# A change to a kernel

A Trainium2 kernel in raw Bass. Each change is traced through the code before it is run; then its result is given, and at the end why.

## The kernel

This version passes the check below. Parts that the changes do not touch are left out, as marked.

~~~python
from contextlib import ExitStack, contextmanager
import numpy as np
import concourse.bass as bass
from concourse import mybir
F32 = mybir.dt.float32
BF16 = mybir.dt.bfloat16
F16 = mybir.dt.float16
F32R = mybir.dt.float32r
I32 = mybir.dt.int32
I16 = mybir.dt.int16
FP8 = mybir.dt.float8e4
ALU = mybir.AluOpType
# ... lines 13 to 15 left out
P = 128
# ... lines 17 to 19 left out
H = 16
HD = D // H
# ... lines 22 to 24 left out
CH = 512
HALF = S // 2
KQ = HD * 3
KM = KQ + 2
ROWS = P // 2
# ... lines 30 to 32 left out
Q_SCALE = HD ** -0.5
# ... lines 34 to 39 left out
FIRST_SEMAPHORE, PHASE_SEMAPHORES = 142, 56
# ... lines 41 to 44 left out
def phase(nc):
    number = nc.next_id()
    turns = PHASES_SO_FAR[id(nc)] = PHASES_SO_FAR.get(id(nc), 0) + 1
    first = FIRST_SEMAPHORE + PHASE_SEMAPHORES * (turns % 2)
    sems = []
    def sem(name):
        assert len(sems) < PHASE_SEMAPHORES
        sems.append(nc.alloc_semaphore(name=f"{name}_{number}", num=first + len(sems)))
        return sems[-1]
# ... lines 54 to 58 left out
    def __init__(self, eng, sem, start=0):
        self.eng, self.sem, self.n = eng, sem, start
# ... lines 61 to 64 left out
def attention_phase(nc, e, keys, causal, masked, loads, query, key, value, ahead, projection, normed, eps, kept=None,
                    masks_ahead=False, select=False, later=(), prefetch=(), layer=0, scale_next=None, reach_of=None):
    k_tiles = tiles(keys, P)
    nk = len(k_tiles)
    slots = []
    for kt, (a, n) in enumerate(k_tiles):
        for half in range(2):
            first = max(0, a - half * HALF) if causal else 0
            if first < HALF:
                slots.append((kt, n, half, first, causal and a // HALF == half, half == 1))
    ns = len(slots)
    units = []
    for t in range(NT):
        cut = tiles((t + 1) * P, CH) if causal else tiles(keys, -(-keys // -(-keys // CH)))
        units += [(t, i, a, w, causal and a + w == (t + 1) * P) for i, (a, w) in enumerate(cut)]
    nu = len(units)
    pieces_max = max(u[1] for u in units) + 1
    M_BANKS, S_FIRST, O_BANK, P_SLOTS = 3, 3, 7, 4
    FRONT = 4
    work = [(job, dst, o, a, n) for o in range(NC) for job, length, dst in ((query, S, e.qd), (key, keys, e.kd))
            for a, n in tiles(length, CH)]
    n_first = len(work) // NC
    turned_front = work[0][0][0] is None
    led = 0 if turned_front else 2
    last_wide = max(i for i, job in enumerate(work) if job[-1] == CH)
    front = ([("cut", i) for i in range(last_wide)] + [("value", t) for t in range(led)]
             + [("cut", i) for i in range(last_wide, len(work))] + [("value", t) for t in range(led, nk)])
    place = {item: f for f, item in enumerate(front)}
    width = [HALF - slot[3] for slot in slots]
    lead = (0.46 if masks_ahead else 0.36 if causal else 0.28 if not masked else 0.21) * sum(width)
    turn = max(n for n in range(ns) if sum(width[n + 1:ns - 2]) >= lead)
    ring = list(range(turn + 1, ns)) + list(range(turn + 1))
    share, passed = {}, 0
    for n in ring:
        passed += width[n]
        share[n] = nu * passed // sum(width)
    before = {n: share[ring[i - 1]] if i else 0 for i, n in enumerate(ring)}
    early_units = share[ns - 1]
    with ExitStack() as held, phase(nc) as sem:
        number = nc.next_id()
        slots_memory = held.enter_context(nc.sbuf_tensor(f"parts_{number}", [P, NC * S + NC * D + 2 * P], F32))[:, :]
        parts = slots_memory[:, S:S + SLOTS * CH].bitcast(F16).rearrange("p (i s n) -> p i s n", i=SLOTS, s=2)
        stacks = [held.enter_context(nc.sbuf_tensor(f"stack{i}_{number}", [P, 2 * S], F16))[:, :] for i in range(3)]
        ks, qs = [m[:, 0:S] for m in stacks], [m[:, S:2 * S] for m in stacks]
        max_chain, max_out, max_in = sem("max_chain"), sem("max_out"), sem("max_in")
# ... lines 110 to 115 stand in the diff
        loaded = sem("loaded") if loads else None
        units_in = sem("units_in")
        if reach_of is not None:
            reach_in, reaches, scale_chain = sem("reach_in"), sem("reaches"), sem("scale_chain")
        stored = [sem(f"stored{i}") for i in range(SLOTS)]
        o_out = [sem(f"o_out{i}") for i in range(2)]
        later_in = sem("later_in") if later else None
        pads_set = sem("pads_set") if keys % P else None
        diagonal_set = sem("diagonal_set") if causal else None
        sums_in, rec_made, rec_out, scaled = sem("sums_in"), sem("rec_made"), sem("rec_out"), sem("scaled")
        rec_in = [sem(f"rec_in{c}") for c in range(NC)]
# ... lines 127 to 134 left out
        if select:
            selected = sem("selected")
        v_weights, v_source, v_bias = value
        O_PS = e.ps[:, O_BANK, :]
# ... lines 139 to 141 left out
        at += NC * D
        sums = [slots_memory[:, at + c * P:at + c * P + P] for c in range(NC)]
        last_row, shift = sums[0], e.shift
        rec = [stacks[1 + c].bitcast(F32) for c in range(NC)]
        rows_of, heads_of = (P, P - HD), (slice(0, 8), slice(8, H - 1))
        residual = e.x_nat if kept is None else kept
        PAIR_BANKS = (1, 2, 3, 4, 5, 6, O_BANK, 0)
        OPENED = 4
        of_O = e.osb[(H - 1) % 2]
        def out_bank(t):
            return e.ps[:, PAIR_BANKS[t // 2], (t % 2) * D:(t % 2) * D + D]
        def total(t):
            return out_bank(t) if t < 2 * OPENED else residual[:, t, :]
        MAX_STEPS = 5
        def S_PS(g):
            first = S_FIRST + 2 * (g % 2)
            return e.ps[:, first:first + 2, :].rearrange("p a b -> p (a b)")
        def front_bank(item):
            return e.ps[:, S_FIRST + place[item] % FRONT, :]
        def store(eng, i):
            job, dst, o, a, n = work[i]
            eng.wait_ge(high, i + 1)
            eng.wait_ge(low, i + 1)
            eng.dma_start(dst[8 * o:8 * o + 8, :, :, a:a + n].rearrange("h d s t -> (h d) s t"),
                          parts[:, i % SLOTS, :, 0:n]).then_inc(stored[i % SLOTS], 16)
        def stored_until(eng, count):
            for j in range(SLOTS):
                eng.wait_ge(stored[j], 16 * len(range(j, count, SLOTS)))
        def quarter(j, rows=32):
            return slice(32 * j, 32 * j + rows)
        def group_rows(stack, g, row, rows):
            return stack[g * ROWS + row:g * ROWS + row + rows, :]
        def place_last(eng, half, some):
            eng.wait_ge(last_scaled, 2 * half + 2)
            eng.wait_ge(scaled, 2 * NC)
            two = slice(2 * half, 2 * half + 2)
            for j in some:
                eng.dma_start(heads_out[1][7:P:8, :].rearrange("d (b j c) -> d b j c", j=4, c=P)[:, two, j, :],
                              of_O[quarter(j, HD), :].rearrange("d (b c) -> d b c", c=P)[:, two, :]).then_inc(last_in[half], 16)
        with nc.Block() as block:
            @block.sync
            def _(sp):
                def load(h):
# ... lines 185 to 187 left out
                    if h >= 3:
                        sp.wait_ge(s_ready, (h - 2) * ns)
                    for row, (k_part, q_part) in zip(range(0, KQ, HD), ((0, 0), (0, 1), (1, 0))):
                        for g in range(2):
                            sp.dma_start(group_rows(ks[b], g, row, HD)[:, 0:keys], e.kd[h, :, k_part, 0:keys]).then_inc(stack_in[b], 16)
                            sp.dma_start(group_rows(qs[b], g, row, HD), e.qd[h, :, q_part, :]).then_inc(stack_in[b], 16)
# ... lines 194 to 207 left out
                def keep_out(h):
                    sp.wait_ge(o_copied, h + 1)
                    src = e.osb[h % 2]
                    sp.dma_start(e.sd[h].rearrange("(b j c) -> j b c", j=4, c=P),
                                 src[HD:P:32, :].rearrange("j (b c) -> j b c", c=P)).then_inc(o_out[h % 2], 16)
                    for j in range(4):
                        sp.dma_start(heads_out[h // 8][h % 8:P:8, :].rearrange("d (b j c) -> d b j c", j=4, c=P)[:, :, j, :],
                                     src[quarter(j, HD), :].rearrange("d (b c) -> d b c", c=P)).then_inc(o_out[h % 2], 16)
# ... lines 216 to 226 left out
                def load_inverse(c):
                    sp.wait_ge(rec_out, 16 * (c + 1))
                    sp.wait_ge(s_ready, (14 + c) * ns)
                    for a in range(0, S, HALF):
                        src = e.rd[8 * c:8 * c + 8, a:a + HALF].unsqueeze(0).broadcast_to([HD, 8, HALF])
# ... lines 232 to 236 left out
                if reach_of is not None:
# ... lines 238 to 246 left out
                if reach_of is not None:
# ... lines 248 to 251 left out
                for c in range(NC):
                    sp.dma_start(w_out[:, c, :], projection[c * P:(c + 1) * P].rearrange("(h d) o -> d h o", d=HD)).then_inc(o_weights_in, 16)
                place_max(0)
                for h in range(H):
                    if h + 2 < H:
# ... lines 257 to 261 left out
                    if h + 1 < H:
# ... lines 263 to 268 left out
                    elif h == 11:
# ... lines 270 to 278 left out
                sp.wait_ge(pv_done, H * nk)
                if masks_ahead:
                    sp.wait_ge(mask_chain, 4 * NT + 8 * NT2)
                first = 0 if scale_next is None else 4
                for dst, src in prefetch[:first]:
                    sp.dma_start(dst, src).then_inc(weights_in, 16)
                for dst, src in prefetch[first:]:
                    sp.dma_start(dst, src).then_inc(fetched, 16)
                if first:
                    sp.wait_ge(weights_in, 16 * first)
                if prefetch:
                    sp.wait_ge(fetched, 16 * len(prefetch[first:]))
            @block.gpsimd
            def _(pool):
                for i in range(1, len(work), 2):
                    store(pool, i)
                if reach_of is not None:
# ... lines 296 to 298 left out
                if v_bias:
                    if loads:
                        pool.wait_ge(loaded, 16 * len(loads))
                    shift = e.bv_row.rearrange("p (h d) -> p h d", h=H)
                    for t, (a, n) in enumerate(k_tiles):
                        pool.wait_ge(v_kept, t + 1)
                        nc.gpsimd.tensor_tensor(e.values[0:n, t, :, 0:HD], e.values[0:n, t, :, 0:HD],
# ... lines 306 to 308 left out
                if not select:
                    pool.wait_ge(exp_done, 1)
                    for t in range(NT):
                        add_bias(t)
                if masks_ahead:
# ... lines 314 to 316 left out
                    for t in range(NT):
                        wide = tiles(S2, -(-S2 // 4))
                        pieces += [("mask", t, P, wide[0:2]), ("mask", t, P, wide[2:4])]
                        if t < NT2:
                            wide = tiles(S, CH)
# ... lines 322 to 324 left out
                    def fetch(i):
                        name, t, rows, cut = pieces[i]
                        start, end = cut[0][0], cut[-1][0] + cut[-1][1]
                        if i >= 2:
                            pool.wait_ge(mask_chain, read_by[i - 2])
                        nc.gpsimd.dma_start(stages[i % 2].bitcast(I32)[0:rows, 0:end - start],
                                            e.d[name][t * P:t * P + rows, start:end]).then_inc(mask_in[i % 2], 16)
                    fetch(0)
                    for i, (name, t, rows, cut) in enumerate(pieces):
# ... lines 334 to 336 left out
                        for a, n in cut:
                            stage = stages[i % 2][0:rows, a - cut[0][0]:a - cut[0][0] + n]
# ... lines 339 to 341 left out
                            else:
                                chain.link(nc.gpsimd.tensor_scalar(stage, stage.bitcast(I32), 0.0, None, ALU.is_equal))
                                chain.link(nc.gpsimd.tensor_copy(e.mask_one[0:rows, t, a:a + n], stage, saturate=False))
                        read_by.append(chain.n)
                if select:
                    for h in range(H):
                        for n, (kt, rows, half, first, diagonal, last) in enumerate(slots):
                            if diagonal:
                                pool.wait_ge(exp_done, h * ns + n + 1)
                                crossed = e.prob[(h * nk + kt) % P_SLOTS][:, kt * P:(kt + 1) * P]
                                nc.gpsimd.affine_select(crossed, crossed, [[1, P]], ALU.is_ge, 0.0, base=0,
                                                        channel_multiplier=-1).then_inc(selected, 1)
                        for t in range(2 * h, min(2 * h + 2, NT)):
                            add_bias(t)
                if scale_next is not None:
# ... lines 357 to 359 left out
            def _(act):
                def copy_out(h):
                    act.wait_ge(pv_done, (h + 1) * nk)
                    if h >= 2:
                        act.wait_ge(o_out[h % 2], 80 * (h // 2))
                    nc.scalar.activation(e.osb[h % 2], O_PS, ACT.Copy).then_inc(o_copied, 1)
                def cut_high(i):
# ... lines 367 to 370 left out
                    nc.scalar.activation(parts[:, i % SLOTS, 0, 0:n], front_bank(("cut", i))[:, 0:n], ACT.Identity,
                                         bias=0.0 if bias is None else bias[:, o:o + 1]).then_inc(high, 1)
                if loads:
                    act.wait_ge(loaded, 16 * len(loads))
                for kind, i in front:
                    if kind == "cut":
                        cut_high(i)
                    else:
                        n = k_tiles[i][1]
                        act.wait_ge(front_made, place[kind, i] + 1)
                        source = front_bank((kind, i))[0:n, 0:D].rearrange("p (h d) -> p h d", h=H)
                        nc.scalar.activation(e.values[0:n, i, :, 0:HD], source, ACT.Copy).then_inc(v_kept, 1)
                for h in range(H):
                    for n, (kt, rows, half, first, diagonal, last) in enumerate(slots):
                        g = h * ns + n
                        tile = h * nk + kt
                        act.wait_ge(s_ready, g + 1)
                        if tile >= P_SLOTS:
                            act.wait_ge(pv_done, tile - P_SLOTS + 1)
                        nc.scalar.activation(e.prob[tile % P_SLOTS][0:rows, half * HALF + first:(half + 1) * HALF],
                                             S_PS(g)[0:rows, first:HALF], ACT.Exp,
                                             scale=e.exp_scale[0:rows, layer:layer + 1]).then_inc(exp_done, 1)
                        if n == 0 and h:
                            copy_out(h - 1)
                copy_out(H - 1)
                nc.scalar.activation(e.std, e.eps5.broadcast_to([P, NT]), ACT.Sqrt).then_inc(rooted, 1)
                act.wait_ge(rooted, 1)
                for half in range(2):
                    place_last(act, half, (2, 3))
                for g in range(NT // 4):
                    four = slice(4 * g, 4 * g + 4)
                    act.wait_ge(measured, g + 1)
                    nc.scalar.activation(e.std[:, four], e.mv[:, four, 1], ACT.Sqrt, bias=eps).then_inc(rooted, 1)
                    if kept is not None and g < OPENED // 2:
                        for t in range(4 * g, 4 * g + 4, 2):
                            both = e.ps[:, PAIR_BANKS[t // 2], :].rearrange("p (t c) -> p t c", t=2)
                            nc.scalar.activation(kept[:, t:t + 2, :], both, ACT.Copy)
# ... lines 408 to 411 left out
                    if g:
                        act.wait_ge(turned_back, 2 * g - 1)
                        nc.scalar.activation(e.xT[:, 0, (g - 1) * CH:g * CH], e.ps[:, PAIR_BANKS[2 * g - 2], :], ACT.Copy)
                act.wait_ge(turned_back, 2 * g + 1)
                nc.scalar.activation(e.xT[:, 0, g * CH:(g + 1) * CH], e.ps[:, PAIR_BANKS[2 * g], :], ACT.Copy)
            @block.tensor
            def _(pe):
# ... lines 419 to 422 left out
                def made(kind, i):
                    bank_free(place[kind, i])
                    bank = front_bank((kind, i))
                    (w, bias, src), dst, o, a, n = work[i]
                    if w is None:
                        for t in range(n // P):
                            at, place_of = bank[:, t * P:(t + 1) * P], a // P + t
                            rows = slice(place_of * 2 * D + src * D + o * P, place_of * 2 * D + src * D + (o + 1) * P)
                            nc.tensor.matmul(at, e.rot_own[:, rows], e.ident, start=True, stop=False)
                            last = nc.tensor.matmul(at, e.rot_added[:, 2 * place_of + src, :], e.ident, start=False, stop=True)
                    else:
                        for c in range(NC):
                            last = nc.tensor.matmul(bank[:, 0:n], w[:, c, o * P:(o + 1) * P],
                                                    src[:, c, a:a + n], start=(c == 0), stop=(c == NC - 1))
                    last.then_inc(front_made, 1)
                def value_part(t, c):
                    (a, n), bank = k_tiles[t], front_bank(("value", t))
                    if c == 0:
                        bank_free(place["value", t])
                    part = nc.tensor.matmul(bank[0:n, 0:D], v_source[:, c, a:a + n], v_weights[:, c, :],
# ... lines 443 to 456 stand in the diff
                                                ks[b][rows, a:a + w], start=True, stop=True)
                    last.then_inc(unit_ready, 1)
                def scores(h, n):
                    kt, rows, half, first, diagonal, _ = slots[n]
                    diagonal = diagonal and not select
                    g, b = h * ns + n, h % 3
                    if n == 0:
                        pe.wait_ge(max_in, 32 * (h + 1))
                    if g >= 2:
                        pe.wait_ge(exp_done, g - 1)
                    groups = -(-rows // 32)
                    for bank in range(2):
                        lo, hi = max(first, bank * CH), (bank + 1) * CH
                        if lo >= hi:
                            continue
                        crossed = diagonal and lo == first
                        at = bank * ROWS
                        for j in range(groups):
                            last = nc.tensor.matmul(S_PS(g)[quarter(j), lo:hi], ks[b][at:at + KM, kt * P + 32 * j:kt * P + 32 * j + 32],
                                                    qs[b][at:at + KM, half * HALF + lo:half * HALF + hi],
                                                    start=True, stop=not (crossed or masked))
                        if crossed:
                            for j in range(groups):
                                own = at + 32 * (j % 2)
                                last = nc.tensor.matmul(S_PS(g)[quarter(j), lo:lo + P], e.ident16[at:at + ROWS, own:own + 32],
                                                        e.lower16[at:at + ROWS, j // 2, :], start=False, stop=True)
                    if not masked:
                        last.then_inc(s_ready, 1)
                def mask_scores(h, n):
                    kt, rows, half, first, diagonal, _ = slots[n]
                    g = h * ns + n
                    for bank in range(2):
                        lo, hi = bank * CH, (bank + 1) * CH
                        for j in range(-(-rows // 32)):
                            last = nc.tensor.matmul(S_PS(g)[quarter(j), lo:hi], e.big16[0:rows, quarter(j)],
# ... lines 492 to 516 stand in the diff
                    for i in range(2):
                        add_heads(t + i, 0)
                def add_heads(t, c):
                    opens, closes = t >= 2 * OPENED and c == 0, c == NC - 1 and (t >= 2 * OPENED or t % 2 == 1)
                    return nc.tensor.matmul(out_bank(t), heads_out[c][:, t * P:(t + 1) * P], w_out[:, c, :],
                                            start=opens, stop=closes)
                def turn_back(g):
                    pe.wait_ge(normed_sem, 4 * g + 4)
                    for c in range(NC):
                        bank = e.ps[:, PAIR_BANKS[2 * g + c], :]
                        for i in range(4):
                            last = nc.tensor.transpose(bank[:, i * P:(i + 1) * P], normed[:, 4 * g + i, c * P:(c + 1) * P], e.ident)
# ... lines 529 to 539 left out
                all_units, first_values = nu + early_units, NC * (FRONT if causal else 6)
# ... lines 541 to 543 left out
                    valued += 1
                for u in range(all_units):
                    unit(u // nu, u % nu)
                    due = (NC * nk - first_values) * (u + 1) // all_units if causal else NC * ((u + 1) // 3)
                    while valued < min(NC * nk, first_values + due):
                        value_part(valued // NC, valued % NC)
                        valued += 1
                pe.wait_ge(v_kept, nk)
                pe.wait_ge(low, len(work))
                pe.wait_ge(parts_set, 4)
                pe.wait_ge(units_in, 32 * 3)
                for n in range(2):
# ... lines 556 to 578 stand in the diff
                pe.wait_ge(scaled, NC)
                open_totals(0)
                pe.wait_ge(o_copied, H)
                pe.wait_ge(parts_set, 6)
                nc.tensor.matmul(e.ps[:, 0, :], last_row, of_O, start=True, stop=True).then_inc(sums_spread, 1)
                pe.wait_ge(exp_done, H * ns)
                for t in range(2, 2 * OPENED, 2):
                    open_totals(t)
                pe.wait_ge(scaled, 2 * NC)
                pe.wait_ge(last_in[0], 16 * 4)
                for t in range(2 * OPENED):
                    add_heads(t, 1).then_inc(summed, 1)
# ... lines 591 to 601 left out
            def _(dve):
                def cut_low(i):
                    (w, bias, src), dst, o, a, n = work[i]
                    bank = front_bank(("cut", i))[:, 0:n]
                    dve.wait_ge(high, i + 1)
                    if bias is None:
                        nc.vector.tensor_tensor(parts[:, i % SLOTS, 1, 0:n], bank, parts[:, i % SLOTS, 0, 0:n],
                                                ALU.subtract).then_inc(low, 1)
                    else:
                        nc.vector.scalar_tensor_tensor(out=parts[:, i % SLOTS, 1, 0:n], in0=bank, scalar=bias[:, o:o + 1],
                                                       in1=parts[:, i % SLOTS, 0, 0:n], op0=ALU.add,
                                                       op1=ALU.subtract).then_inc(low, 1)
                def unit(h, u):
                    t, piece, a, w, diagonal = units[u]
                    g = h * nu + u
                    dve.wait_ge(unit_ready, g + 1)
                    src = e.ps[:, g % M_BANKS, 0:w]
                    dst = e.mpart[h % 2][:, t, piece:piece + 1]
                    if diagonal:
                        if g >= 3:
                            dve.wait_ge(unit_used, g - 2)
                        nc.vector.tensor_tensor_reduce(out=e.scrap[:, t % 3, 0:w], in0=src, in1=e.scrap[:, 3, CH - w:CH],
                                                       scale=1.0, scalar=-3.0e38, op0=ALU.add, op1=ALU.max,
                                                       accum_out=dst).then_inc(unit_used, 1)
                    elif masked:
                        if g >= 4:
                            dve.wait_ge(unit_used, g - 3)
                        nc.vector.tensor_tensor_reduce(out=e.scrap[:, g % 4, 0:w], in0=src, in1=e.mask_add[:, t, a:a + w],
                                                       scale=1.0, scalar=-3.0e38, op0=ALU.add, op1=ALU.max,
                                                       accum_out=dst).then_inc(unit_used, 1)
                    else:
                        nc.vector.tensor_reduce(dst, src, AX, ALU.max).then_inc(unit_used, 1)
                def finish_max(h, step):
# ... lines 635 to 642 left out
                    elif step == 2:
                        made = nc.vector.tensor_scalar(high, e.mrest, MAX_UNITS[1] / MAX_UNITS[0], None, ALU.mult)
                    elif step == 3:
                        made = nc.vector.scalar_tensor_tensor(out=low, in0=high, scalar=-MAX_UNITS[0] / MAX_UNITS[1], in1=e.mrest,
                                                              op0=ALU.mult, op1=ALU.add)
                    elif step == 4:
# ... lines 649 to 657 left out
                def scale_ahead():
# ... lines 659 to 661 left out
                    product, bias = (e.reach[:, a:a + 6].rearrange("p (k i) -> p k i", k=2) for a in (2, 8))
                    chain.link(nc.vector.tensor_tensor(e.reach[:, 0:1], e.reach[:, 0:1], e.reach[:, 1:2], ALU.max))
                    of_ctx = product[:, 1, 0:3:2]
                    chain.link(nc.vector.tensor_scalar(of_ctx, of_ctx, e.reach[:, 0:1], None, ALU.mult))
                    chain.link(nc.vector.scalar_tensor_tensor(out=bounds, in0=product, scalar=float(D), in1=bias,
# ... lines 667 to 678 left out
                def invert_last(b):
                    if b == 0:
                        dve.wait_ge(sums_spread, 1)
                    turn = e.scrap_last[:, b * P:(b + 1) * P]
                    nc.vector.reciprocal(turn, e.ps[:, 0, chunks[b]]).then_inc(inverted, 1)
                    dve.wait_ge(inverted, b + 1)
                    nc.vector.tensor_tensor(of_O[:, chunks[b]], of_O[:, chunks[b]], turn, ALU.mult).then_inc(last_scaled, 1)
# ... lines 686 to 696 left out
                def centre_of(g):
                    four = slice(4 * g, 4 * g + 4)
# ... lines 699 to 703 left out
                def keep_turned(g):
                    dve.wait_ge(turned_back, 2 * g + 2)
                    nc.vector.tensor_copy(e.xT[:, 1, g * CH:(g + 1) * CH], e.ps[:, PAIR_BANKS[2 * g + 1], :])
                if keys % P:
                    for b in range(3):
                        nc.vector.memset(ks[b][:, keys:nk * P], 1.0).then_inc(pads_set, 1)
                for m in e.mpart:
                    nc.vector.memset(m, -3.0e38).then_inc(parts_set, 1)
                nc.vector.memset(e.values[:, :, :, HD], 1.0).then_inc(parts_set, 1)
                nc.vector.memset(O_PS, 0.0).then_inc(parts_set, 1)
                if causal:
                    nc.vector.memset(e.scrap[:, 3, 0:CH - P], 0.0).then_inc(diagonal_set, 1)
                    nc.vector.tensor_copy(e.scrap[:, 3, CH - P:], e.upper16).then_inc(diagonal_set, 1)
                if loads:
                    dve.wait_ge(loaded, 16 * len(loads))
                for i in range(len(work)):
                    cut_low(i)
                    if reach_of is not None and i in (5, 7):
                        reach((i - 5) // 2)
                dve.wait_ge(parts_set, 4)
                if causal:
                    dve.wait_ge(diagonal_set, 2)
                for u in range(nu):
                    unit(0, u)
                for h in range(1, H):
                    for u in range(nu):
                        if u < MAX_STEPS:
                            finish_max(h - 1, u)
                        unit(h, u)
                        if h == 1 and u == MAX_STEPS and reach_of is not None:
# ... lines 734 to 737 left out
                for step in range(MAX_STEPS):
                    finish_max(H - 1, step)
                scale(0)
                nc.vector.tensor_copy(last_row.rearrange("p (j r) -> p j r", j=4),
                                      e.ident.rearrange("p (j r) -> p j r", j=4)[:, :, HD:HD + 1].broadcast_to([P, 4, P // 4])).then_inc(parts_set, 1)
                invert(1)
                scale(1)
                chunks = [slice(b * P, (b + 1) * P) for b in range(4)]
# ... lines 746 to 766 left out
def scale_weights(nc, e, number):
    for i, bias in enumerate((e.bq_col, e.bk_col)):
        weights, factor = e.w_a[:, :, i * D:(i + 1) * D], e.down[:, i, number:number + 1]
        nc.gpsimd.tensor_scalar(weights, weights, factor, None, ALU.mult)
        nc.gpsimd.tensor_scalar(bias, bias, factor, None, ALU.mult)
def rope_phase(nc, e, more, arena_end, product_names, bias_names):
    G = 4
    N = G * 2 * H
    groups = NT // G
    ROW = G * 2 * D
    with phase(nc) as sem, nc.sbuf_tensor(f"turning_{nc.next_id()}", [P, 4 * ROW + 4 * P], F32) as turning:
        w_in, small_in, later_in, whole = sem("w_in"), sem("small_in"), sem("later_in"), sem("whole")
# ... lines 779 to 788 left out
        later += [(wide[:, i * P:(i + 1) * P], e.d[n]) for i, n in enumerate(("masked", "upper"))]
        later += [(wide[g * ROWS:(g + 1) * ROWS, 2 * P:].rearrange("p (k c) -> p k c", k=2),
                   e.d["lower"].rearrange("(k p) c -> p k c", k=2)) for g in range(2)]
        later += more
        per_head = e.w_a.rearrange("p k (r d) -> p (k r) d", d=HD)
# ... lines 794 to 797 left out
        def ps_rows(g):
            return e.ps[:, (g % 2) * G:(g % 2) * G + G, :].rearrange("p t (r d) -> p (t r) d", d=HD)
        def heads(ap, g):
            return ap[:, g * ROW:(g + 1) * ROW].rearrange("p (r h d) -> p r h d", h=H, d=HD)
        def table(ap, g, dims):
            rows = ap.rearrange("p t a d -> p (t a) d")[:, 2 * G * g:2 * G * (g + 1), dims]
            return rows.unsqueeze(2).broadcast_to([P, 2 * G, H, dims.stop - dims.start])
        low, high = slice(0, HD // 2), slice(HD // 2, HD)
        factors = e.factors
        with nc.Block() as block:
            @block.sync
            def _(sp):
                for i, name in enumerate(("L0_attn_Wq", "L0_attn_Wk")):
                    sp.dma_start(e.w_a[:, :, i * D:(i + 1) * D], e.d[name].rearrange("(k p) o -> p k o", p=P)).then_inc(w_in, 16)
                for g, (a, n) in enumerate(tiles(S, CH)):
# ... lines 813 to 822 left out
                for i in range(2):
                    sp.dma_start(e.units[i:i + 1].rearrange("o (k n) -> o k n", k=4),
                                 unit_row[:, i, :].unsqueeze(1).broadcast_to([1, 4, CH])).then_inc(later_in, 16)
                sp.wait_ge(later_in, 16 * (len(later) + 2))
            @block.tensor
            def _(pe):
                pe.wait_ge(centred, 1)
                for g in range(groups):
# ... lines 831 to 833 left out
                    for i in range(G):
                        t = g * G + i
                        for c in range(NC):
                            last = nc.tensor.matmul(e.ps[:, (g % 2) * G + i, :], e.xT[:, c, t * P:(t + 1) * P],
# ... lines 838 to 840 left out
            def _(act):
# ... lines 842 to 845 left out
                act.wait_ge(whole, 1)
                for g in range(groups):
# ... lines 848 to 854 left out
                    nc.scalar.activation(e.r_std[g % 2], e.r_var[g % 2], ACT.Sqrt, bias=e.eps5, scale=1.0 / HD).then_inc(rooted, 1)
                    if g == 1:
                        act.wait_ge(tables, 2)
                        for half in range(2):
                            some = slice(half * NT, (half + 1) * NT)
                            added = e.rot_const.rearrange("p t a d -> p (t a) d")[:, some].unsqueeze(2).broadcast_to([P, NT, P // HD, HD])
                            nc.scalar.activation(e.rot_added.rearrange("p r (h d) -> p r h d", d=HD)[:, some], added, ACT.Copy)
            @block.gpsimd
            def _(pool):
                chain = Chain(pool, table_chain)
                pool.wait_ge(small_in, 16 * (2 + len(small)))
                shape = [P, NT, 2, HD]
                def by_token(ap, dims=slice(0, HD)):
# ... lines 868 to 870 left out
                def turned(out, factors):
# ... lines 872 to 876 left out
                turned(e.rot_sin, e.gamma_s).then_inc(tables, 1)
                nc.gpsimd.tensor_tensor(e.rot_const, by_token(e.rope_cos), by_dim(e.beta_s), ALU.mult)
                chain.link(turned(e.rot_part, e.beta_s))
                nc.gpsimd.tensor_tensor(e.rot_const, e.rot_const, e.rot_part, ALU.add).then_inc(tables, 1)
            @block.vector
            def _(dve):
                nc.vector.memset(e.ones_row, 1.0)
                nc.vector.memset(e.eps5, 1e-5)
                nc.vector.memset(e.eps10, 1e-10).then_inc(whole, 1)
# ... lines 886 to 888 left out
                nc.vector.tensor_reduce(e.r_inv[0][:, 0:NC * 2 * H], per_head, AX, ALU.add).then_inc(inverse, 1)
                dve.wait_ge(inverse, 1)
                nc.vector.scalar_tensor_tensor(out=per_head, in0=e.r_inv[0][:, 0:NC * 2 * H].unsqueeze(2).broadcast_to([P, NC * 2 * H, HD]),
                                               scalar=-1.0 / HD, in1=per_head, op0=ALU.mult, op1=ALU.add).then_inc(centred, 1)
# ... lines 893 to 900 left out
                first = e.bounds[:, 0, 0:1]
                dve.wait_ge(small_in, 16 * (2 + len(small)))
                scales.link(nc.vector.tensor_reduce(first, factors, AX, ALU.max, apply_absolute_value=True))
                to_powers(nc, scales, first, e.up[:, 0, 0:1], e.down[:, 0, 0:1], 8.0 * 2.0 / TOP)
# ... lines 905 to 907 left out
                def measure(g):
# ... lines 909 to 911 left out
                    nc.vector.tensor_reduce(e.r_var[g % 2], square[g % 2].rearrange("p (r d) -> p r d", d=HD), AX,
                                            ALU.add).then_inc(spread, 1)
                def scale(g):
# ... lines 915 to 922 left out
                    nc.vector.tensor_tensor(y[g % 2].rearrange("p (r d) -> p r d", d=HD), ps_rows(g),
                                            e.r_inv[g % 2].unsqueeze(2).broadcast_to([P, N, HD]), ALU.mult).then_inc(scaled, 1)
                def rotate(g):
# ... lines 926 to 928 left out
                    own, pairs = heads(y[g % 2], 0), y[g % 2].rearrange("p (r h d two) -> p r h d two", h=H, d=HD // 2, two=2)
                    nc.vector.tensor_tensor(heads(e.rot_own, g), own, table(e.rot_cos, g, slice(0, HD)), ALU.mult).then_inc(rotated, 1)
# ... lines 931 to 934 left out
                    some = slice(g * ROW, (g + 1) * ROW)
                    nc.vector.tensor_tensor(e.rot_own[:, some], e.rot_own[:, some], e.rot_other[:, some], ALU.add)
# ... lines 937 to 947 left out
def fp8_phase(nc, e, prefetch, scale_next):
    groups = NT // 4
    with phase(nc) as sem:
# ... lines 951 to 953 left out
        made, used, totalled, turned, kept_act, kept_dve = (sem(n) for n in (
            "made", "used", "totalled", "turned", "kept_act", "kept_dve"))
# ... lines 956 to 960 left out
        pairs += [[(e.xT[:, c, a:a + n], e.xq[:, c, a:a + n], 0) for c in range(NC)] for a, n in tiles(S, CH)]
        normed = (e.x_nat, e.cn)
        def product_bank(t):
            return e.ps[:, t % 2, 0:D]
        def total_bank(p):
            return e.ps[:, 2 + p % 4, :]
        def total(k, t):
            return e.x_nat[:, t, :] if k else total_bank(t // 2)[:, (t % 2) * D:(t % 2) * D + D]
        def turn_bank(g, c):
            return e.ps[:, (6 if g % 2 == 0 else 0) + c, :]
        def rounded(p):
            return e.rounded_pairs[:, (p % 4) * 2 * D:(p % 4 + 1) * 2 * D]
        with nc.Block() as block:
            @block.sync
            def _(sp):
# ... lines 976 to 984 left out
            def _(pool):
# ... lines 986 to 990 left out
            def _(pe):
# ... lines 992 to 1009 left out
                def turn(g):
# ... lines 1011 to 1014 left out
                    for c in range(NC):
# ... lines 1016 to 1018 left out
                        last.then_inc(turned, 1)
# ... lines 1020 to 1022 left out
                for g in range(groups):
                    turn(g)
            @block.scalar
            def _(act):
                def root(k, g):
                    four = slice(4 * g, 4 * g + 4)
# ... lines 1029 to 1035 left out
                def keep(g):
                    act.wait_ge(turned, 2 * g + 1)
                    nc.scalar.activation(e.xT[:, 0, g * CH:(g + 1) * CH], turn_bank(g, 0), ACT.Copy).then_inc(kept_act, 1)
# ... lines 1039 to 1048 left out
            def _(dve):
# ... lines 1050 to 1097 left out
                def centre_of(k, g):
                    four = slice(4 * g, 4 * g + 4)
# ... lines 1100 to 1104 left out
                def keep(g):
                    dve.wait_ge(turned, 2 * g + 2)
                    nc.vector.tensor_copy(e.xT[:, 1, g * CH:(g + 1) * CH], turn_bank(g, 1)).then_inc(kept_dve, 1)
# ... lines 1108 to 1136 left out
def mlp_phase(nc, e, eps, prefetch, scale_next):
    nf = FF // P
    with phase(nc) as sem:
# ... lines 1140 to 1142 left out
        normed_sem, turned, kept_act, kept_dve, fetched = (sem(n) for n in (
            "normed", "turned", "kept_act", "kept_dve", "fetched"))
        weights_in = sem("weights_in")
        with nc.Block() as block:
            chunks = tiles(S, CH)
            def turn_bank(g, c):
                return e.ps[:, 2 * (g % 2) + c, :]
            @block.sync
            def _(sp):
# ... lines 1152 to 1158 left out
            def _(pool):
                chain = Chain(pool, ahead_chain)
                for t in range(NT):
                    chain.link(nc.gpsimd.tensor_tensor(e.x_nat[:, t, :], e.x_nat[:, t, :], e.middle[:, t, :], ALU.add))
# ... lines 1163 to 1166 left out
            def _(pe):
                def up(i, a):
                    for f in range(nf):
# ... lines 1170 to 1172 left out
                        for c in range(NC):
                            last = nc.tensor.matmul(e.ps[:, g % 4, :], e.w_fc[:, c, f * P:(f + 1) * P],
                                                    e.xT[:, c, a:a + CH], start=(c == 0), stop=(c == NC - 1))
                        last.then_inc(up_ready, 1)
                def down(i):
                    pe.wait_ge(act_done, (i + 1) * nf)
                    for t in range(4):
# ... lines 1180 to 1182 left out
                        for f in range(nf):
                            last = nc.tensor.matmul(e.ps[:, 4 + g % 4, 0:D], e.hT[i % 2][:, f, t * P:(t + 1) * P],
                                                    e.w_mp[:, f, :], start=(f == 0), stop=(f == nf - 1))
                        last.then_inc(down_ready, 1)
                def turn(g):
# ... lines 1188 to 1191 left out
                    for c in range(NC):
# ... lines 1193 to 1195 left out
                        last.then_inc(turned, 1)
# ... lines 1197 to 1206 left out
            def _(act):
# ... lines 1208 to 1216 left out
                def keep(g):
                    act.wait_ge(turned, 2 * g + 1)
                    nc.scalar.activation(e.xT[:, 0, g * CH:(g + 1) * CH], turn_bank(g, 0), ACT.Copy).then_inc(kept_act, 1)
# ... lines 1220 to 1239 left out
            def _(dve):
                def measure(g, some):
                    for t in range(4 * g + some.start, 4 * g + some.stop):
                        dve.wait_ge(down_ready, t + 1)
                        dve.wait_ge(ahead, t + 1)
                        nc.vector.tensor_tensor(e.x_nat[:, t, :], e.ps[:, 4 + t % 4, 0:D], e.x_nat[:, t, :], ALU.add).then_inc(added, 1)
# ... lines 1246 to 1258 left out
                def keep(g):
                    dve.wait_ge(turned, 2 * g + 2)
                    nc.vector.tensor_copy(e.xT[:, 1, g * CH:(g + 1) * CH], turn_bank(g, 1)).then_inc(kept_dve, 1)
# ... lines 1262 to 1278 left out
def moe_phase(nc, e):
# ... lines 1280 to 1284 left out
    with phase(nc) as sem, nc.sbuf_tensor(f"w2_{nc.next_id()}", [P, E * ni * D], F32) as w2_memory, \
# ... lines 1286 to 1315 left out
        with nc.Block() as block:
            shape3, shape4 = [P, NT, E], [P, NT, E, E]
            @block.sync
            def _(sp):
# ... lines 1320 to 1349 left out
            def _(pool):
# ... lines 1351 to 1377 left out
            def _(pe):
# ... lines 1379 to 1430 left out
                def pair_up(i, which, start, ready):
                    bank = (a_bank, b_bank)[which](i)
# ... lines 1433 to 1494 left out
            def _(act):
# ... lines 1496 to 1500 left out
                def keep_x(i):
                    act.wait_ge(x_turned, i + 1)
                    nc.scalar.activation(e.pair_xT[i % 2].rearrange("p k n -> p (k n)"), e.ps[:, 5, 0:D], ACT.Copy).then_inc(x_kept, 1)
# ... lines 1504 to 1510 left out
                for i in range(PAIR_TILES + 1):
# ... lines 1512 to 1518 left out
                    if i:
# ... lines 1520 to 1522 left out
                        nc.scalar.activation(e.pair_hT[(i - 1) % 2].rearrange("p i n -> p (i n)"), e.ps[:, 4, :], ACT.Copy).then_inc(h_kept, 1)
# ... lines 1524 to 1546 left out
            def _(dve):
                chain = Chain(dve, chain_sem)
                def gate_step(n):
# ... lines 1550 to 1565 left out
                    elif n == 2:
                        chain.link(nc.vector.tensor_tensor(e.g_gt, e.g_gt, e.g_eq, ALU.add))
                        chain.link(nc.vector.tensor_reduce(e.g_b, e.g_gt, AX, ALU.add))
                        nc.vector.tensor_scalar(e.selected[:, 0:NT, :], e.g_b, 2.0, None, ALU.is_lt).then_inc(chosen, 1)
# ... lines 1570 to 1729 left out
def build(nc, dram, out):
    e = Env()
    e.d, e.out = dram, out
    with ExitStack() as ctx, ExitStack() as early:
        def sb(name, cols, dt=F32, rows=P, until=ctx):
            return until.enter_context(nc.sbuf_tensor(name, [rows, cols], dt))[:, :]
# ... lines 1736 to 1748 left out
        values = sb("vall", NT * H * (HD + 1))
        e.vall = natural(values[:, 0:NT * D])
        e.values = values.rearrange("p (t h d) -> p t h d", t=NT, h=H)
# ... lines 1752 to 1774 left out
        e.ps = ctx.enter_context(nc.psum_tensor("ps", [P, 8, CH], F32))
# ... lines 1776 to 1813 left out
        e.middle = natural(take(NT * D))
# ... lines 1815 to 1857 left out
        e.selected = scrap[:, 0:(NT + 1) * E].rearrange("p (t x) -> p t x", x=E)
# ... lines 1859 to 1881 left out
        def cross(names, masked, layer, later=(), prefetch=()):
# ... lines 1883 to 1906 left out
        attention_phase(nc, e, S, True, False, [],
                        (wq_a, e.bq_col, e.xT), (wk_a, e.bk_col, e.xT), (e.w_v, e.xT, True),
                        [row(e.b_row, "L1_attn_b_proj")], d["L1_attn_w_proj"], e.cn, e.eps10, kept=e.middle,
                        select=True, layer=2, prefetch=[mat(e.w_fc, "L1_attn_w_fc"), mat(e.w_mp, "L1_attn_w_mlp_proj"),
# ... lines 1911 to 1922 left out
def constants():
    f = np.float32
    rows, cols = np.arange(P)[:, None], np.arange(P)[None, :]
# ... lines 1926 to 1964 left out
~~~

## The check

Each version is built for the chip and then run in the instruction-level simulator with its race detector on. The run must end, and the outputs must be finite and agree with the reference within bounds. A version can fail by a data race, a semaphore race, a deadlock, NaN or inf, wrong values, a read of memory that it has not written, or a refusal by the build. The simulator fills memory that was never written with NaN and refuses most reads of bytes that still belong to an earlier tile.

## Change 1, to the kernel above

~~~diff
--- before.py
+++ after.py
@@ -110,6 +110,7 @@
         stack_in = [sem(f"stack_in{i}") for i in range(3)]
         unit_ready, unit_used, parts_set = sem("unit_ready"), sem("unit_used"), sem("parts_set")
         s_ready, exp_done, pv_done = sem("s_ready"), sem("exp_done"), sem("pv_done")
+        pv_half = None if masked else sem("pv_half")
         front_made, v_kept, o_copied = sem("front_made"), sem("v_kept"), sem("o_copied")
         v_shifted = sem("v_shifted") if value[2] else None
         high, low = sem("high"), sem("low")
@@ -443,14 +444,14 @@
                                             start=(c == 0), stop=(c == NC - 1))
                     if c == NC - 1:
                         part.then_inc(front_made, 1)
-                def unit(h, u):
+                def unit(h, u, group=None):
                     t, piece, a, w, diagonal = units[u]
                     g, b = h * nu + u, h % 3
                     if u == 0:
                         pe.wait_ge(stack_in[b], 192 * (h // 3 + 1))
                     if g >= M_BANKS:
                         pe.wait_ge(unit_used, g - M_BANKS + 1)
-                    bank, first = e.ps[:, g % M_BANKS, :], g % 2 * ROWS
+                    bank, first = e.ps[:, g % M_BANKS, :], (g % 2 if group is None else group) * ROWS
                     rows = slice(first, first + KQ)
                     for j in range(4):
                         last = nc.tensor.matmul(bank[quarter(j), 0:w], qs[b][rows, t * P + 32 * j:t * P + 32 * j + 32],
@@ -492,25 +493,40 @@
                                                     e.mask_one[0:rows, kt, half * HALF + lo:half * HALF + hi],
                                                     start=False, stop=True)
                     last.then_inc(s_ready, 1)
-                def product(h, n):
-                    kt, rows, _, _, _, _ = slots[n]
-                    tile = h * nk + kt
-                    pe.wait_ge(exp_done, h * ns + n + 1)
+                def opened(h, kt):
                     if select:
-                        pe.wait_ge(selected, tile + 1)
+                        pe.wait_ge(selected, h * nk + kt + 1)
                     if kt == 0 and h:
                         pe.wait_ge(o_copied, h)
-                    if tile == 0 and v_bias:
+                    if kt == 0 and h == 0 and v_bias:
                         pe.wait_ge(v_shifted, nk)
+                def product(h, kt, some, closes):
+                    tile, rows = h * nk + kt, k_tiles[kt][1]
+                    some = slice(some.start, min(some.stop, rows))
                     weights = e.prob[tile % P_SLOTS].rearrange("p (b j q) -> p b j q", j=4, q=P)
                     for j in range(4):
                         b0 = max(0, -(-(kt - j) // 4)) if causal else 0
                         if b0 == 4:
                             continue
-                        end = kt == (12 + j if causal else nk - 1)
-                        last = nc.tensor.matmul(O_PS[quarter(j, HD + 1), b0 * P:CH], e.values[0:rows, kt, h, :],
-                                                weights[0:rows, b0:4, j, :], start=(kt == 0), stop=end)
-                    last.then_inc(pv_done, 1)
+                        end = closes and kt == (12 + j if causal else nk - 1)
+                        last = nc.tensor.matmul(O_PS[quarter(j, HD + 1), b0 * P:CH], e.values[some, kt, h, :],
+                                                weights[some, b0:4, j, :], start=(kt == 0 and some.start == 0), stop=end)
+                    return last
+                def whole(g):
+                    h, kt = g // ns, slots[g % ns][0]
+                    pe.wait_ge(exp_done, g + 1)
+                    opened(h, kt)
+                    product(h, kt, slice(0, P), True).then_inc(pv_done, 1)
+                def upper_keys(g):
+                    h, kt = g // ns, slots[g % ns][0]
+                    pe.wait_ge(exp_done, g + 1)
+                    pe.wait_ge(pv_done, h * nk + kt)
+                    opened(h, kt)
+                    product(h, kt, slice(0, ROWS), False).then_inc(pv_half, 1)
+                def lower_keys(g):
+                    h, kt = g // ns, slots[g % ns][0]
+                    pe.wait_ge(pv_half, h * nk + kt + 1)
+                    product(h, kt, slice(ROWS, P), True).then_inc(pv_done, 1)
                 def open_totals(t):
                     bank = e.ps[:, PAIR_BANKS[t // 2], :]
                     nc.tensor.matmul(bank, e.ident, residual[:, t:t + 2, :].rearrange("p t c -> p (t c)"), start=True, stop=False)
@@ -556,23 +572,45 @@
                     scores(0, n)
                     if masked:
                         mask_scores(0, n)
-                for h in range(H):
-                    for n in range(ns):
-                        if n + 2 < ns:
-                            scores(h, n + 2)
-                        elif h + 1 < H:
-                            scores(h + 1, n + 2 - ns)
-                        turned = h + (1 if n <= turn else 2)
-                        now = range(before[n], share[n]) if turned < H else range(0)
-                        middle = -(-len(now) // 2)
+                lag = 1 if select else 0
+                def ends_tile(g):
+                    return 0 <= g < H * ns and slots[g % ns][5]
+                for g in range(H * ns):
+                    h, n = divmod(g, ns)
+                    if g + 2 < H * ns:
+                        scores(*divmod(g + 2, ns))
+                    turned = h + (1 if n <= turn else 2)
+                    now = range(before[n], share[n]) if turned < H else range(0)
+                    middle = -(-len(now) // 2)
+                    if masked:
                         for u in now[:middle]:
                             unit(turned, u)
-                        if masked and h * ns + n + 2 < H * ns:
-                            mask_scores(h + (n + 2) // ns, (n + 2) % ns)
-                        if slots[n][5]:
-                            product(h, n)
+                        if g + 2 < H * ns:
+                            mask_scores(*divmod(g + 2, ns))
+                        if ends_tile(g):
+                            whole(g)
                         for u in now[middle:]:
                             unit(turned, u)
+                    else:
+                        closing, opening = ends_tile(g - lag - 1), ends_tile(g - lag)
+                        if not closing:
+                            middle = 0
+                        elif not opening:
+                            middle = len(now)
+                        if closing:
+                            lower_keys(g - lag - 1)
+                        for u in now[:middle]:
+                            unit(turned, u, 0)
+                        if opening:
+                            upper_keys(g - lag)
+                        for u in now[middle:]:
+                            unit(turned, u, 1)
+                if not masked:
+                    for g in range(H * ns, H * ns + lag + 1):
+                        if ends_tile(g - lag - 1):
+                            lower_keys(g - lag - 1)
+                        if ends_tile(g - lag):
+                            upper_keys(g - lag)
                 pe.wait_ge(o_weights_in, 16 * NC)
                 pe.wait_ge(biased, NT)
                 pe.wait_ge(unit_used, H * nu)
~~~

### Trace

1. Hunks in order.
 a. A semaphore `pv_half` is added for unmasked phases.
 b. `unit` gains `group`, which picks stack rows 0..47 or 64..111. Its PSUM bank stays `g % M_BANKS`, banks 0 to 2.
 c. `product` is split into `opened`, `product(h, kt, some, closes)`, `whole`, `upper_keys` and `lower_keys`. These touch O_BANK 7, `e.prob`, `e.values`, `pv_half`, `pv_done`, `exp_done`, `selected`, `o_copied` and `v_shifted`.
 d. The main PE loop is flattened over g. `lag` is 1 under `select`, else 0. `lower_keys(g - lag - 1)` and `upper_keys(g - lag)` replace `product`, and a tail loop drains them.

2. Semaphore budget: `assert len(sems) < PHASE_SEMAPHORES` allows 56. The printed allocations leave clear room, but `SLOTS` and lines 127 to 134 are left out, so the total cannot be formed. One more name is small growth.

3. `unit` with a group: are the rows valid? Loads write both `group_rows(ks[b], g, row, HD)` for g in 0, 1, so rows 0..47 and 64..111 hold the same data. Reuse of a bank waits on `unit_used >= g - M_BANKS + 1`, so the earlier write from either row tile has completed and been read. This closes on that wait.

4. Could the two key halves, rows 0..63 and 64..127, collide in bank 7? The Trainium skill's PSUM page says that two TensorE writes from different row tiles of one tiling mode into one bank × quadrant raise a collision. `upper_keys` waits `pv_done >= h*nk + kt`, so every earlier lower half is complete. `lower_keys` waits `pv_half >= h*nk + kt + 1`, so its own upper half is complete. Both increments sit on the last matmul, and matmuls complete in order. The halves never overlap. Units between them write banks 0 to 2 and scores write 3 to 6.

5. Accumulation flags: `start=(kt == 0 and some.start == 0)` gives one clearing matmul per quadrant j for each head, with b0 = 0 covering all 512 columns. The lower half at kt = 0 accumulates. `end` is set only with `closes`, at kt = 12 + j when causal. For kt = 15, j = 3 gives b0 = 3, so `last` is always bound. Operands `e.values[64:128, ...]` and `weights[64:128, ...]` start on the same partition, 64, which is a legal row tile. A ragged last tile of at most 64 rows would make the lower slice empty, but the value of S2 is left out.

6. Prob slot reuse in the select phase. The indices imply S = 2048: `end` at 12 + j, four column blocks of P for each j, NT = 16. The phase is causal, so kt 0..7 have two slots each and kt 8..15 have one, giving ns = 24 and nk = 16. ACT needs `pv_done >= tile - 3` before exp of a tile. In the single-slot region, tile T sits at slot g and tile T−4 at slot g−4, whose lower half is issued at iteration g−2. The scores issued at iteration g wait for exp of slot g. Tile T−4 is closed two iterations earlier, so no cycle arises here.

7. Head boundary, same phase: is the last tile of a head closed before something that depends on it? Take h = 1, g0 = 24. Slot 23 is the last slot of head 0, kt 15, tile 15.
 - Iteration 23: `scores(1, 1)` is slot 25 and waits `exp_done >= 24`, meaning slot 23. Then closing is `ends_tile(21)`, so tile 13 closes and `pv_done` becomes 14. Opening is slot 22, tile 14.
 - Iteration 24: scores for slot 26 wait `exp_done >= 25`, meaning slot 24. ACT reaches that: tile 16 needs `pv_done >= 13`, which holds. Then `lower_keys(22)` makes `pv_done` 15, and `upper_keys(23)` issues the upper half of tile 15.
 - Iteration 25: scores for slot 27 come first and wait `pe.wait_ge(exp_done, g - 1)`, which is `exp_done >= 26`, meaning exp of slot 25. Only after them would `lower_keys(23)` run and lift `pv_done` to 16.

8. What does ACT do between slots 24 and 25? The printed lines are `if n == 0 and h: copy_out(h - 1)`, and `copy_out(0)` begins with `act.wait_ge(pv_done, (h + 1) * nk)`, which is `pv_done >= 16`. ACT is one in-order stream, so exp of slot 25 cannot be issued before this wait passes. `exp_done` stands at 25.
 PE waits at slot 27's scores for `exp_done >= 26`. ACT waits for `pv_done >= 16`. The only increment that could give 16 is `lower_keys(23)`, behind PE's wait. This is a closed cycle.

9. Could another path break it? `pv_done` is incremented only in `whole` and `lower_keys`, and `whole` is used only when masked. `exp_done` is incremented only by ACT's exp. The `g >= 2` guard on the scores wait holds. Units in iterations 24 and 25 add no `pv_done`. No schedule avoids the cycle, since raw streams execute in the written order.

10. Does lag = 0 behave differently? In the unmasked phases without `select`, `lower_keys(g0 - 1)` runs at iteration g0, after scores for slot g0+2 that wait only for exp of slot g0. That exp precedes `copy_out`, so `pv_done` reaches h*nk and ACT continues. The old code called `product` at iteration g0−1, earlier still. Only the extra lag puts `lower_keys` behind a scores wait for an exp that comes after `copy_out`.

11. Is the lagged path really built? The printed call is `attention_phase(nc, e, S, True, False, ..., select=True, layer=2, ...)`, so masked is False, `select` is True and `lag` is 1. Yes.

12. Tail loop with lag 1: g = H*ns and H*ns+1. The first closes the second-last tile and opens the last one, and the second closes the last one. The counts would be complete, but the stream never gets there.

13. Weighing: the PSUM sharing in bank 7 is ordered by `pv_half` and `pv_done`, and the operands are legal. The cycle at the first head boundary of the select phase is certain on every schedule. Possible minor faults (semaphore count, ragged tile) rest on unseen constants and rank below it. The forecast is a hang, with PE on `exp_done >= 26` and ACT on `pv_done >= 16`.

Verdict before the run: it deadlocks (chance of passing: 3 in 100).

### Result

The version deadlocked.

~~~text
DeadlockException: Deadlock detected!
simulate(): machine quiescent with 53 timeline(s) still parked — deadlock:
  core 0 I-34012: parked on SemWait { wait: SyncWait { sync_type: semaphore, id: 213, ant_name: Some("o_copied_33905"), wait_mode: sem_ge_imm, wait_value: Some(1), wait_reg: None }, receive_overhead_ns: 0 }
  core 0 I-34471: parked on SemWait { wait: SyncWait { sync_type: semaphore, id: 208, ant_name: Some("exp_done_33905"), wait_mode: sem_ge_imm, wait_value: Some(27), wait_reg: None }, receive_overhead_ns: 35 }
  core 0 I-35108: parked on SemWait { wait: SyncWait { sync_type: semaphore, id: 209, ant_name: Some("pv_done_33905"), wait_mode: sem_ge_imm, wait_value: Some(16), wait_reg: None }, receive_overhead_ns: 8 }
[cut]
~~~

## Trying a fix

Steps 7 and 8 found this. `pv_done` 16 is ACT's `copy_out(0)`; `o_copied` 1 is SP's `keep_out(0)`; `exp_done` 27 is likely Pool's diagonal wait, not PE's 26, whose line falls in the cut. The repair must issue `lower_keys(23)` before `scores` for slot 27.

~~~diff
--- before.py
+++ after.py
@@ -578,4 +578,7 @@
                 for g in range(H * ns):
                     h, n = divmod(g, ns)
+                    closes_head = not masked and lag > 0 and n == lag and ends_tile(g - lag - 1)
+                    if closes_head:
+                        lower_keys(g - lag - 1)
                     if g + 2 < H * ns:
                         scores(*divmod(g + 2, ns))
@@ -598,5 +601,5 @@
                         elif not opening:
                             middle = len(now)
-                        if closing:
+                        if closing and not closes_head:
                             lower_keys(g - lag - 1)
                         for u in now[:middle]:
~~~

At iteration 25 `lower_keys(23)` needs only the upper half already issued at iteration 24. It lifts `pv_done` to 16, so ACT copies and reaches the exp of slot 25 before PE waits for it. Every later head boundary repeats this, and no count changes. The remaining risk is a left-out wait that ties iteration 24's units to the copied head, or a later fault this one hid; both seem small. Chance of passing: 85 in 100.

The patched version passed the check.

The run confirms that closing the tile ahead of `scores` removes the deadlock; a chip was not tried. The patch cures the fault. It moves the lower half at 15 boundaries. At 14 of them it gives up the close pairing with group 0 units; at the last one no units are due. Moving ACT's `copy_out` one slot later would by the same reasoning also break the cycle, so "must issue" in the try is too strong.

"before PE waits for it" is false: only `lower_keys(23)` must precede that wait. `keep_out(0)` was a guess, since its call is left out.

## Why change 1 failed

The rule comes from the code: each stream runs in order, so a wait can be met only if the increment it needs does not stand behind another wait that depends on it.

Before the change, `product` closed slot 23's tile in iteration 23, ahead of the scores of slot 27 in iteration 25. That order protected `copy_out(0)`.

The skill's hang page names unsatisfiable semaphore waits as a cause of hangs, so a chip would hang too (not run).

The trace in hindsight. The forecast was right, by the true cause. Steps 7 and 8 decided it, and both hold. The message names no engine: its `pv_done` wait on 16 fits ScalarE's `copy_out(0)`, as forecast, and the TensorE wait on 26 stays inferred, since the visible 27 fits Pool's slot 26. Step 2 rested on left-out allocations, and step 5 left the ragged tile open. The patched version keeps both as they were and passes, which settles them for these shapes in the simulator.

To carry over. When a change moves the work that raises a semaphore later in its stream, check, at outer-loop boundaries too, whether another engine waits for that semaphore before giving what the instructions now ahead of that work need.
